# A change to a kernel

A Trainium2 kernel in raw Bass. Each change is traced through the code before it is run; then its result is given, and at the end why.

## The inputs

From the reference program:

~~~python
kernel_name = 'mk_prb_d2_jaxref_r8_0c3c84'
~~~

The reference program's inputs, by name, type and shape:

~~~text
L0_attn_x: float32 [8, 512, 128]
L0_attn_Q: float32 [64, 128, 16]
L0_attn_K: float32 [64, 128, 16]
L0_attn_V: float32 [64, 128, 16]
L0_attn_W: float32 [128, 64, 16]
L0_ffn_router_weight: float32 [32, 128]
L0_ffn_e_score_bias: float32 [32]
L0_ffn_gate_up_proj: float32 [32, 128, 128]
L0_ffn_down_proj: float32 [32, 128, 64]
L0_ffn_shared_gate_w: float32 [128, 128]
L0_ffn_shared_up_w: float32 [128, 128]
L0_ffn_shared_down_w: float32 [128, 128]
L1_attn_norm_w: float32 [128]
L1_attn_Wq: float32 [128, 128]
L1_attn_Wk: float32 [128, 64]
L1_attn_Wv: float32 [128, 64]
L1_attn_Wo: float32 [128, 128]
L1_attn_gate: float32 []
L1_attn_log_temperature: float32 []
L1_ffn_qweights: int32 [6, 128, 128]
L1_ffn_scales: float32 [6, 128, 8]
L1_ffn_biases: float32 [6, 128]
L1_ffn_lora_a: float32 [6, 32, 128]
L1_ffn_lora_b: float32 [6, 128, 32]
L1_ffn_ln_gamma: float32 [3, 128]
L1_ffn_ln_beta: float32 [3, 128]
~~~

## The kernel

This version passes the check below. Parts that the changes do not touch are left out, as marked.

~~~python
from contextlib import ExitStack
import concourse.bass as bass
from concourse import mybir
F32 = mybir.dt.float32
F32R = mybir.dt.float32r
BF16 = mybir.dt.bfloat16
I32 = mybir.dt.int32
U32 = mybir.dt.uint32
ACT = mybir.ActivationFunctionType
ALU = mybir.AluOpType
AX = mybir.AxisListType.X
P = 128
B, T, D = 8, 512, 128
TILES = T // P
H0, DQ = 16, 64
PAIRS = H0 // 2
E, I, TOPK = 32, 64, 6
# ... lines 18 to 20 left out
R, GROUP, NLIN = 32, 16, 6
BLOCKS = NLIN // 2
# ... lines 23 to 31 left out
G = 4
ROUNDS0 = B * PAIRS
# ... lines 34 to 37 left out
NCH = len(CHUNKS)
SCORE_BANK = [0, 2, 4]
SCORE_COL = {3: 0, 2: 0, 0: 384, 1: 0}
TURNS = 5
VHALVES = H0 * DQ // 512
# ... lines 43 to 61 left out
def build(nc, a, out_dram):
    with ExitStack() as ctx:
# ... lines 64 to 91 left out
        lin = sb("lin", [P, NLIN, D])
        bias_col = sb("bias_col", [P, NLIN])
        bias_bf = sb("bias_bf", [P, NLIN, D], BF16)
        bias_on = sb("bias_on", [P, P], BF16)
        ln_g = sb("ln_g", [P, BLOCKS])
        ln_b = sb("ln_b", [P, BLOCKS])
        ident = sb("ident", [P, P])
# ... lines 99 to 109 left out
        mneg = sb("mneg", [P, 2 * TILES])
# ... lines 111 to 133 left out
        spread = crow[:, 0, :].rearrange("p (t d) -> p t d", d=D)
# ... lines 135 to 154 left out
        qw = flat_crow[:, 0:NLIN * D].rearrange("p (n d) -> p n d", n=NLIN).bitcast(I32)
        qs = flat_crow[:, NLIN * D:2 * NLIN * D].rearrange("p (n d) -> p n d", n=NLIN)
        wf = flat_crow[:, 0:NLIN * D].rearrange("p (n d) -> p n d", n=NLIN)
        bias_raw = flat_rrow[:, 0:NLIN * D].rearrange("p (n d) -> p n d", n=NLIN)
        la, lb = (flat_pt[0:R, k * NLIN * D:(k + 1) * NLIN * D].rearrange("p (n d) -> p n d", n=NLIN) for k in (0, 1))
        lora = lin[:, :, :].rearrange("p i o -> p (i o)")
# ... lines 161 to 164 left out
        ht = [room[g][:, T:2 * T] for g in range(G)]
        gt = [room[g][:, 2 * T:3 * T] for g in range(G)]
# ... lines 167 to 173 left out
        bank = [psum[:, i, :] for i in range(8)]
        TURN_BANK0 = [7, 2, 3, 5, 4]
        TURN_BANK0_FIRST = [6, 2, 3, 5, 4]
        def turn_bank(n, s):
            return bank[(TURN_BANK0 if n % PAIRS else TURN_BANK0_FIRST)[s]]
# ... lines 179 to 185 stand in the diff
            return bank[7]
        WEIGHTS_BANK = bank[6]
        UNIT_BANKS = [bank[0:2], bank[2:4]]
        def qk_banks(n):
            if n < ROUNDS0 and n % PAIRS < 3:
                return [(bank[4], bank[5]), (bank[6], bank[5]), (bank[7], bank[6])][n % PAIRS]
            if n >= ROUNDS0 and (n - ROUNDS0) % G == 1:
                return bank[4], bank[5]
# ... lines 194 to 199 stand in the diff
            return (bank[0], bank[2]) if half else (bank[6], bank[3])
        def copied1(n):
            return ROUNDS0 + n - n // G
        x_loaded = [sem(f"x_loaded{i}") for i in range(B)]
# ... lines 204 to 241 left out
        qk_lo_ready = sem("qk_lo_ready")
# ... lines 243 to 251 left out
        scored1 = [sem(f"scored1_{c}") for c in range(NCH)]
        max1_ready = [sem(f"max1_ready{c}") for c in range(NCH)]
        exp1_done = [[sem(f"exp1_done{c}{h}") for h in range(2)] for c in range(NCH)]
        turned1 = [sem(f"turned1_{s}") for s in range(TURNS)]
        pt1_ready = [sem(f"pt1_ready{s}") for s in range(TURNS)]
# ... lines 257 to 279 left out
        x1_ready = sem("x1_ready")
# ... lines 281 to 295 left out
        gt_ready = sem("gt_ready")
        f_done = sem("f_done")
        h_ready = sem("h_ready")
        ffn_done = sem("ffn_done")
        ffn_ready = sem("ffn_ready")
# ... lines 301 to 304 left out
            return n * NCH + c + 1
        exp_count = max_count
        def score_bank(n, c):
            return SCORE_BANK[c]
# ... lines 309 to 315 stand in the diff
            return pt1 if k % 2 else pt
        block = ctx.enter_context(nc.Block())
        x_v = a["x"].rearrange("b (t p) d -> b p t d", p=P)
        out_v = out_dram.rearrange("b (t p) d -> b p t d", p=P)
        GROUPS = B // G
# ... lines 321 to 344 left out
        w1_loads += [(qs[g * GROUP:(g + 1) * GROUP, :, :], a["qs"][g, :, :].partition_broadcast(GROUP)) for g in range(D // GROUP)]
        W1_LOADS = 16 * len(w1_loads)
        @block.sync
        def _(sp):
# ... lines 349 to 408 left out
            for half in range(2):
                t = slice(half * TILES // 2, (half + 1) * TILES // 2)
                sp.wait_ge(rows_ready, B + half)
# ... lines 412 to 414 left out
        def _(pool):
# ... lines 416 to 434 left out
            for half in range(2):
                s = slice(half * TILES // 2, (half + 1) * TILES // 2)
                pool.wait_ge(var_ready, half + 1)
# ... lines 438 to 440 left out
            def spread_sums1(n):
                pool.wait_ge(rinv_ready, ROUNDS0 + 2 * n + 2)
# ... lines 443 to 445 left out
                pool.tensor_copy(spread[:, :, :].rearrange("p t (h m) -> p t h m", h=H1),
                                 heads.unsqueeze(3).to_broadcast([P, TILES, H1, HD1])).then_inc(spread_ready, 1)
# ... lines 448 to 480 left out
            def second_layer_weights():
# ... lines 482 to 487 left out
                pool.tensor_tensor(lin[:, :, :], lin[:, :, :], wf, ALU.add).then_inc(lin_ready, 1)
# ... lines 489 to 510 left out
            for q in range(GROUPS):
                n0 = q * G
                def inv_sqrt(k, g):
                    s = slice((n0 + g) * TILES, (n0 + g + 1) * TILES)
                    pool.wait_ge(var1_ready, (q * BLOCKS + k) * G + g + 1)
                    setup.step(pool.tensor_tensor(rstd[:, s], var[:, s], mhalf[:, s], ALU.pow))
                    pool.tensor_tensor(nmr[:, s], nmean[:, s], rstd[:, s], ALU.mult).then_inc(nmr_ready, 1)
                def add_rows1(g):
                    pool.wait_ge(tr1_done[g], q + 1)
                    pool.tensor_tensor(xn1[g], xn1[g], x_all[:, n0 + g, :, :], ALU.add).then_inc(xr_ready[g], 1)
                def inv_norms(g, half):
                    c = slice(half * TILES // 2 * (H1 + KV1), (half + 1) * TILES // 2 * (H1 + KV1))
                    pool.wait_ge(ss1_ready, n0 + g + 1)
                    pool.tensor_tensor(rn1[:, g, c], ss1[:, g, c], mhalf[:, 0:TILES // 2 * (H1 + KV1)], ALU.pow).then_inc(rn1_ready, 1)
                def norm_qk(g):
                    pool.wait_ge(rn1_ready, 2 * (n0 + g) + 2)
                    rn = rn1[:, g, :].rearrange("p (t h) -> p t h", t=TILES)
                    setup.step(pool.tensor_tensor(rn[:, :, 0:H1], rn[:, :, 0:H1], temp1[:, 1:2].unsqueeze(1).to_broadcast([P, TILES, H1]), ALU.mult))
                    qv = qkv1[g][:, :, 0:H1 * HD1].rearrange("p t (h d) -> p t h d", d=HD1)
                    kv = qkv1[g][:, :, H1 * HD1:QK].rearrange("p t (h d) -> p t h d", d=HD1)
                    pool.tensor_tensor(qv, qv, rn[:, :, 0:H1].unsqueeze(3).to_broadcast([P, TILES, H1, HD1]), ALU.mult)
                    kn_v = kn1[g].rearrange("p t (h r d) -> p t h r d", r=H1 // KV1, d=HD1)
                    for r in range(H1 // KV1):
                        last = pool.tensor_tensor(kn_v[:, :, :, r, :], kv,
                                                  rn[:, :, H1:H1 + KV1].unsqueeze(3).to_broadcast([P, TILES, KV1, HD1]), ALU.mult)
                    last.then_inc(qkn_ready, 1)
# ... lines 537 to 543 left out
                if q == 0:
# ... lines 545 to 547 left out
                    inv_norms(0, 0)
                    inv_sqrt(1, 0)
                    inv_norms(0, 1)
                else:
                    add_rows1(2)
                    inv_norms(0, 0)
                    inv_sqrt(0, 3)
                    inv_norms(0, 1)
                    inv_sqrt(1, 0)
                inv_sqrt(1, 1)
                norm_qk(0)
                inv_sqrt(1, 2)
                inv_sqrt(1, 3)
                inv_norms(1, 0)
# ... lines 562 to 571 stand in the diff
                    norm_qk(g)
                for g in range(G):
                    spread_sums1(n0 + g)
                    if q == 0 and 0 < g < G - 1:
# ... lines 576 to 581 left out
        def _(act):
# ... lines 583 to 591 left out
            for half in range(2):
                c = slice(half * T // 2, (half + 1) * T // 2)
                act.wait_ge(tr_done, half + 1)
                act.activation(xt_hi[:, 0, c], bank[4 + half][:, 0:T // 2], ACT.Copy).then_inc(xt_hi_ready, 1)
# ... lines 596 to 602 left out
            def second_layer_weights():
# ... lines 604 to 608 left out
                act.activation(lora[:, 512:NLIN * D], bank[5][:, 0:NLIN * D - 512], ACT.Copy).then_inc(lora_taken, 1)
# ... lines 610 to 631 left out
            def take_values(b, fills):
                for f in fills:
                    t, half = f // VHALVES, f % VHALVES
                    act.wait_ge(v_done, b * FILLS + f + 1)
                    act.activation(v_all[:, t, half * 512:(half + 1) * 512], bank[4 + f % 2], ACT.Copy).then_inc(v_taken, 1)
# ... lines 637 to 645 left out
            def exps1(k, c, h):
                act.wait_ge(max1_ready[c], k + 1)
                if k:
                    act.wait_ge(turned1[4 if c == 2 else 2 * c + h], k)
                if c == 0 and k >= 2:
                    act.wait_ge(rinv_ready, ROUNDS0 + k - 1)
                for t in CHUNKS[c]:
                    w, o, s = P * (t + 1), SCORE_COL[t], slice(h * TILES + t, h * TILES + t + 1)
                    last = act.activation(probs[:, h * HALF + PROB[t]:h * HALF + PROB[t] + w], bank[score_bank1(k, c) + h][:, o:o + w],
                                          ACT.Exp, bias=mneg[:, s], accum_out=rsum[:, k % 2, s])
                last.then_inc(exp1_done[c][h], 1)
            def take_tile1_1(k):
                act.wait_ge(turned1[4], k + 1)
                act.activation(turned_rows1(k)[:, :, 0:2, 1, :], turn_bank1(k, 4).rearrange("p (h j q) -> p h j q", h=2, q=P), ACT.Copy).then_inc(pt1_ready[4], 1)
            def take_sums1(n):
                act.wait_ge(sums_turned, n + 1)
                act.wait_ge(y_divided, ROUNDS0 + n)
                act.activation(rrow[:, 0, :], SUMS, ACT.Copy).then_inc(rrow_ready, 1)
# ... lines 664 to 688 left out
            def first_layer(b):
# ... lines 690 to 725 left out
                for u in range(UNITS):
# ... lines 727 to 729 left out
                    if b == B - 1:
                        if u in ROWS1_AFTER:
                            act.wait_ge(y_done, ROUNDS0)
# ... lines 733 to 749 left out
            def take_ht(q, g, first=0):
                act.wait_ge(tr1_done[g], q + 1)
                act.activation(ht[g], bank[first + g], ACT.Copy).then_inc(ht_ready[g], 1)
# ... lines 753 to 765 left out
            for q in range(GROUPS):
                n0 = q * G
                def take_qkv1(g):
                    act.wait_ge(qkv1_done, n0 + g + 1)
                    act.wait_ge(x1_rstd_ready, n0 + g + 1)
                    o = psum[:, 6:8, :].rearrange("p b n -> p (b n)")
                    for t in range(TILES):
                        k = (n0 + g) * TILES + t
                        last = act.activation(qkv1[g][:, t, :], o[:, t * QKV1:(t + 1) * QKV1], ACT.Copy, scale=rsmall[:, 0, k:k + 1])
                    last.then_inc(qkv1_ready, 1)
                def norm(k, g):
                    act.wait_ge(nmr_ready, (q * BLOCKS + k) * G + g + 1)
# ... lines 778 to 780 left out
                def gelu(k, g):
                    act.wait_ge(znt_done, (q * BLOCKS + k) * G + g + 1)
                    act.activation(gt[g], bank[4 + g % 2], ACT.Gelu, scale=ln_g[:, k:k + 1], bias=ln_b[:, k:k + 1]).then_inc(gt_ready, 1)
                if q == 0:
# ... lines 785 to 790 left out
                    take_ht(q, 3)
                    take_qkv1(0)
                else:
                    take_ht(q, 2)
                    norm(0, 0)
                    gelu(0, 0)
                    norm(0, 1)
                    take_qkv1(0)
# ... lines 799 to 806 stand in the diff
                norm(1, 0)
                take_qkv1(3)
                gelu(1, 0)
                norm(1, 1)
                gelu(1, 1)
                round_q(ROUNDS0 + n0, 1.0)
# ... lines 813 to 816 left out
                round_k(ROUNDS0 + n0)
# ... lines 818 to 826 left out
                def copy_y1(g):
                    act.wait_ge(y_done, ROUNDS0 + n0 + g + 1)
                    act.activation(y1t[g], bank[6], ACT.Copy).then_inc(y_ready, 1)
                exps1(2 * n0, 0, 0)
# ... lines 831 to 836 stand in the diff
                    if g:
# ... lines 838 to 849 stand in the diff
                    take_tile1_1(ka)
                    exps1(kb, 1, 0)
                    exps1(kb, 1, 1)
                    exps1(kb, 2, 0)
                    exps1(kb, 2, 1)
                    if g + 1 < G:
                        exps1(kb + 1, 0, 0)
# ... lines 857 to 868 stand in the diff
            chain = Chain(dve, dve_chain, 0)
            def stats0(b):
                dve.wait_ge(x_loaded[b], 16)
# ... lines 872 to 874 left out
            def variances0(b):
# ... lines 876 to 879 left out
                dve.tensor_scalar(var[:, s], mv[:, s, 1], EPS, None, ALU.add).then_inc(var_ready, 1)
# ... lines 881 to 899 left out
            def over_experts(v):
                return v.unsqueeze(2).to_broadcast([P, TILES, E])
            sm, ri = route_sum[:, 0, :], route_sum[:, 1, :]
            chosen = corr[:, :, 0:E]
            def take_logits(b):
# ... lines 905 to 909 left out
                dve.tensor_tensor(rl[:, :, :], rl[:, :, :], lg[:, :, 0, :], ALU.add).then_inc(logits_taken, 1)
                dve.wait_ge(logits_taken, b + 1)
                chain.step(dve.tensor_reduce(sm, rl[:, :, :], AX, ALU.max, negate=True))
                dve.tensor_tensor(rl[:, :, :], rl[:, :, :], over_experts(sm), ALU.add).then_inc(rl_ready, 1)
            def route_probabilities(b):
                dve.wait_ge(rexp_done, b + 1)
                chain.step(dve.tensor_reduce(sm, rexp[:, :, :], AX, ALU.add))
# ... lines 917 to 954 left out
            def rest_q(n, scale):
                dve.wait_ge(qk_hi_ready, n * 2 + 1)
                dve.scalar_tensor_tensor(qk_lo[:, n % 2, 0, :], qk_banks(n)[0], scale, qk_hi[:, n % 2, 0, :].bitcast(F32),
                                         ALU.mult, ALU.subtract).then_inc(qk_lo_ready, 1)
            def rest_k(n):
                dve.wait_ge(qk_hi_ready, n * 2 + 2)
                dve.tensor_tensor(qk_lo[:, n % 2, 1, :], qk_banks(n)[1], qk_hi[:, n % 2, 1, :].bitcast(F32), ALU.subtract).then_inc(qk_lo_ready, 1)
# ... lines 962 to 976 left out
            def take_turned1(k, steps):
                for s in steps:
                    dve.wait_ge(turned1[s], k + 1)
                    dve.tensor_copy(turned_rows1(k)[:, s % 2, :, 3 - s // 2, :], turn_bank1(k, s).rearrange("p (j q) -> p j q", q=P)).then_inc(pt1_ready[s], 1)
            def row_maxima1(k, c):
                dve.wait_ge(scored1[c], k + 1)
                for t in CHUNKS[c]:
                    b, o = score_bank1(k, c), SCORE_COL[t]
                    last = dve.tensor_reduce(mneg_h[:, :, t], psum[:, b:b + 2, o:o + P * (t + 1)], AX, ALU.max, negate=True)
                last.then_inc(max1_ready[c], 1)
            def invert_sums1(k):
                if k % 2 == 0 and k:
                    dve.wait_ge(spread_ready, k // 2)
                for c in range(NCH):
                    for h in range(2):
                        dve.wait_ge(exp1_done[c][h], k + 1)
                dve.reciprocal(rinv1[:, k % 2 * 2 * TILES:(k % 2 + 1) * 2 * TILES], rsum[:, k % 2, :]).then_inc(rinv_ready, 1)
            def first_variances(half):
# ... lines 995 to 998 left out
                dve.tensor_scalar(var[:, s], mv[:, s, 1], EPS, None, ALU.add).then_inc(var_ready, 1)
# ... lines 1000 to 1004 left out
            for half in range(2):
                c = slice(half * T // 2, (half + 1) * T // 2)
                dve.wait_ge(xt_hi_ready, half + 1)
                dve.tensor_tensor(xt_lo[:, 0, c], bank[4 + half][:, 0:T // 2], xt_hi[:, 0, c].bitcast(F32), ALU.subtract).then_inc(xt_lo_ready, 1)
# ... lines 1009 to 1026 left out
            def add_rows(b):
                dve.wait_ge(acc_turned, b + 1)
                x = x_all[:, b, :, :].rearrange("p t d -> p (t d)")
                dve.tensor_tensor(x, x, rows_bank(b), ALU.add).then_inc(x1_ready, 1)
# ... lines 1031 to 1074 left out
            def row_stats(b, src, out_sem):
# ... lines 1076 to 1083 left out
                dve.tensor_scalar(var[:, s], mv[:, s, 1], EPS, None, ALU.add).then_inc(out_sem, 1)
# ... lines 1085 to 1092 left out
            def stats1(q, k, g):
                dve.wait_ge(lin_done, (q * BLOCKS + k) * G + g + 1)
                row_stats(q * G + g, rows(bank[g]), var1_ready)
            for g in range(G - 1):
                stats1(0, 0, g)
            norm_rows1(0, G - 1)
            for q in range(GROUPS):
                n0 = q * G
                def square_qk(g):
                    dve.wait_ge(qkv1_ready, n0 + g + 1)
                    chain.step(dve.tensor_tensor(sq1[g], qkv1[g][:, :, 0:QK], qkv1[g][:, :, 0:QK], ALU.mult))
                    chain.step(dve.tensor_reduce(ss1[:, g, :].rearrange("p (t h) -> p t h", t=TILES), sq1[g].rearrange("p t (h d) -> p t h d", d=HD1), AX, ALU.add))
                    dve.tensor_scalar(ss1[:, g, :], ss1[:, g, :], EPS_L2 * EPS_L2, None, ALU.max).then_inc(ss1_ready, 1)
                def add_hidden(k, g):
                    dve.wait_ge(f_done, (q * (BLOCKS - 1) + k) * G + g + 1)
                    dve.scalar_tensor_tensor(ht[g], bank[g], bias_col[:, 2 * k + 1:2 * k + 2], ht[g], ALU.add, ALU.add).then_inc(h_ready, 1)
                def take_ffn(g):
# ... lines 1110 to 1116 stand in the diff
                square_qk(0)
                if q:
                    stats1(q, 0, 3)
                add_hidden(0, 1)
                stats1(q, 1, 0)
                square_qk(1)
                add_hidden(0, 2)
                stats1(q, 1, 1)
                square_qk(2)
                add_hidden(0, 3)
# ... lines 1127 to 1132 stand in the diff
                stats1(q, 2, 1)
                add_hidden(1, 2)
                rest_k(ROUNDS0 + n0)
                add_hidden(1, 3)
# ... lines 1137 to 1148 stand in the diff
                    dve.wait_ge(rows_done, n0 + g + 1)
                    dve.tensor_tensor(x_all[:, n0 + g, :, :].rearrange("p t d -> p (t d)"), rows1_bank(g), xn1[g].rearrange("p t d -> p (t d)"),
                                      ALU.add).then_inc(rows_ready, 1)
                for g in range(G):
                    ka = 2 * (n0 + g)
                    kb = ka + 1
                    if g:
                        take_turned1(ka - 1, [2])
# ... lines 1157 to 1174 stand in the diff
                    elif q + 1 < GROUPS:
                        dve.wait_ge(rows_ready, n0 + 1)
# ... lines 1177 to 1184 stand in the diff
                    if q == 0 and 0 < g < G - 1:
                        b = B - 3 + g
                        dve.wait_ge(x1_ready, b + 1)
                        row_stats(b, x_all[:, b, :, :], x1_var_ready)
                take_turned1(2 * (n0 + G) - 1, [2])
                if q + 1 < GROUPS:
                    dve.wait_ge(rows_ready, n0 + 2)
                    norm_rows1(n0 + G, 1)
                if q + 1 == GROUPS:
                    dve.wait_ge(rrow_ready, n0 + G)
                    halves = [slice(h * T // 2, (h + 1) * T // 2) for h in range(2)]
                    for h, c in enumerate(halves):
                        dve.wait_ge(y_done, ROUNDS0 + n0 + G + h)
                        dve.tensor_tensor(y1t[G - 1][:, c], last_banks(h)[0][:, c], rrow[:, 0, c], ALU.mult).then_inc(y_divided, 1)
                    x, past = (v.rearrange("p t d -> p (t d)") for v in (x_all[:, B - 1, :, :], xn1[G - 1]))
                    for h, c in enumerate(halves):
                        dve.wait_ge(rows_done, n0 + G + h)
                        dve.tensor_tensor(x[:, c], last_banks(h)[1][:, c], past[:, c], ALU.add).then_inc(rows_ready, 1)
                    break
# ... lines 1204 to 1214 stand in the diff
                    dve.wait_ge(rows_ready, n0 + G)
                    norm_rows1(n0 + G, G - 1)
                    stats1(q + 1, 0, 2)
        @block.tensor
        def _(pe):
            mm = nc.tensor.matmul
            K = dict(skip_group_check=True)
            def transpose_rows(dst, src):
                for t in range(TILES):
                    last = nc.tensor.transpose(dst[:, t * P:(t + 1) * P], src[:, t, :], ident[:, :])
                return last
            pe.wait_ge(ident_ready, 1)
            def keep_at_work(times):
                for _ in range(times):
                    mm(bank[0][:, 0:P], ident[:, :], ident[:, :], start=True, stop=True)
            keep_at_work(WARM)
            def add_lora():
                pe.wait_ge(lora_loaded, 16 * len(lora_loads))
                o = psum[:, 4:6, :].rearrange("p b n -> p (b n)")
                for i in range(NLIN):
                    last = mm(o[:, i * D:(i + 1) * D], la[:, i, :], lb[:, i, :], start=True, stop=True)
# ... lines 1236 to 1241 left out
            def project_values(b, fills):
                for f in fills:
                    t, half = f // VHALVES, f % VHALVES
                    if f >= 2:
                        pe.wait_ge(v_taken, b * FILLS + f - 1)
                    else:
                        pe.wait_ge(qk_lo_ready, b * PAIRS * 2 + f + 1)
# ... lines 1249 to 1251 left out
                    w = [v[:, 2, half * n:(half + 1) * n, :].rearrange("p n m -> p (n m)") for v in (wqkv_hi, wqkv_lo)]
                    split_matmul(nc, bank[4 + f % 2], (xt_hi[:, b % 2, c], xt_lo[:, b % 2, c]), w, True, True).then_inc(v_done, 1)
            ROWS0 = [slice(0, DQ), slice(DQ, 2 * DQ)]
            def score_products(rnd, c, masked=False):
                hi, lo = qk_hi[:, rnd % 2, :, :], qk_lo[:, rnd % 2, :, :]
                for i, t in enumerate(CHUNKS[c]):
                    w, o = P * (t + 1), SCORE_COL[t]
                    qs_, ks = slice(t * P, (t + 1) * P), slice(0, w)
                    for n, (ql, kl) in enumerate(((hi, hi), (hi, lo), (lo, hi))):
                        for h, r in enumerate(ROWS0):
                            ins = mm(bank[score_bank(rnd, c) + h][:, o:o + w], ql[r, 0, qs_], kl[r, 1, ks], start=i == 0 and n == 0 and not masked, stop=masked, **K)
# ... lines 1263 to 1283 left out
            def tile_products1(k, c, t):
                product1(k, c, t, 0)
                product1(k, c, t, 1)
                return product1(k, c, t, 2)
# ... lines 1288 to 1295 left out
            def masks1(k, c, first=False):
                return masks(score_bank1(k, c), c, first)
            def turn1(k, s):
                blocks(turn_bank1(k, s), s).then_inc(turned1[s], 1)
# ... lines 1300 to 1312 left out
            def turn_sums0(b):
                pe.wait_ge(rinv_ready, (b + 1) * PAIRS)
                pe.wait_ge(pt_ready, (b + 1) * PAIRS * (TURNS - 1))
                nc.tensor.transpose(SUMS[0:PAIRS * 2 * TILES, 0:P], rinv0[:, :], ident[:, :]).then_inc(rinv0_turned, 1)
# ... lines 1317 to 1341 left out
            def unit_down(b, u):
# ... lines 1343 to 1349 left out
                split_matmul(nc, ACC, (down_hi[:, u, :], down_lo[:, u, :]), (hm_hi[u % 3], hm_lo[u % 3]), u == 0, False, **K).then_inc(down_done, 1)
# ... lines 1351 to 1355 left out
            def turn_acc(b):
                pe.wait_ge(acc_copied, b + 1)
                for t in range(TILES):
                    last = nc.tensor.transpose(rows_bank(b)[:, t * P:(t + 1) * P], acc_cols[:, t * P:(t + 1) * P], ident[:, :])
                last.then_inc(acc_turned, 1)
            def turn_rows(q, g, first=0):
                pe.wait_ge(row1_ready[g], q + 1)
                transpose_rows(bank[first + g], xn1[g]).then_inc(tr1_done[g], 1)
# ... lines 1364 to 1385 left out
            def turn_weights(b):
                pe.wait_ge(comb_ready, b + 1)
                nc.tensor.transpose(WEIGHTS_BANK[:, 0:P], rexp[:, :, :].rearrange("p t e -> p (t e)"), ident[:, :]).then_inc(combt_done, 1)
# ... lines 1389 to 1391 left out
            def score_group(n):
# ... lines 1393 to 1402 left out
                if p < PAIRS - 1:
                    pe.wait_ge(qk_lo_ready, (n + 1) * 2 + 2)
# ... lines 1405 to 1415 left out
            def slot(n):
# ... lines 1417 to 1427 left out
                if p == PAIRS - 1:
                    if b:
                        pe.wait_ge(x1_ready, b)
# ... lines 1431 to 1450 left out
            def first_head(b):
# ... lines 1452 to 1458 left out
                pe.wait_ge(qk_lo_ready, n * 2 + 2)
# ... lines 1460 to 1469 left out
            def units(b):
# ... lines 1471 to 1482 left out
                for u in range(2, UNITS):
                    project_unit(b, u)
                    if b < B - 1:
# ... lines 1486 to 1493 left out
                        if b == 0 and u == LORA_AFTER:
                            pe.wait_ge(qk_lo_ready, PAIRS * 2 + 2)
# ... lines 1496 to 1498 left out
                    elif u in TURN1_AFTER:
# ... lines 1500 to 1502 left out
                        if g == 2:
                            pe.wait_ge(y_ready, ROUNDS0)
# ... lines 1505 to 1525 left out
            def lin_in(q, k, g):
                if k:
                    pe.wait_ge(h_ready, (q * (BLOCKS - 1) + k - 1) * G + g + 1)
# ... lines 1529 to 1546 left out
            for q in range(GROUPS):
                n0 = q * G
                def turn_q(g):
                    pe.wait_ge(qkn_ready, n0 + g + 1)
                    transpose_rows(qk_banks(ROUNDS0 + n0 + g)[0], qkv1[g][:, :, 0:H1 * HD1]).then_inc(qk_done, 1)
                def turn_k(g):
                    transpose_rows(qk_banks(ROUNDS0 + n0 + g)[1], kn1[g]).then_inc(qk_done, 1)
                def weigh_batch(g):
                    v1 = (H1 + KV1) * HD1
                    for s in range(TURNS):
                        pe.wait_ge(pt1_ready[s], 2 * (n0 + g) + 2)
                    weigh_values(bank[6],
                                 [((pt, pt1)[j][:, h, :, :, :], lambda k, c=v1 + j * HD1: qkv1[g][:, k, c:c + HD1]) for j in range(2) for h in range(2)], HD1)
                def weigh_last(g):
                    v1 = (H1 + KV1) * HD1
                    for s in range(TURNS):
                        pe.wait_ge(pt1_ready[s], 2 * (n0 + g) + 2)
                    heads = [((pt, pt1)[j][:, h, :, :, :], v1 + j * HD1) for j in range(2) for h in range(2)]
                    for half in range(2):
                        Y = last_banks(half)[0]
                        for k in range(2 * half + 2):
                            lo, hi = max(k, 1, 2 * half), 2 * half + 2
                            for i, (rows_t, c) in enumerate(heads):
                                last = mm(Y[i * HD1:(i + 1) * HD1, lo * P:hi * P], qkv1[g][:, k, c:c + HD1], rows_t[:, k, lo:hi, :].rearrange("p t q -> p (t q)"),
                                          start=(k == 0), stop=(k == 2 * half + 1), tile_position=(0, i * HD1), **K)
                        if half == 0:
                            for i, (rows_t, c) in enumerate(heads):
                                last = mm(Y[i * HD1:(i + 1) * HD1, 0:P], qkv1[g][:, 0, c:c + HD1], rows_t[:, 3, 2, :], start=False, stop=True,
                                          tile_position=(0, i * HD1), **K)
                        last.then_inc(y_done, 1)
                def project_qkv(g):
# ... lines 1578 to 1580 left out
                    elif q == 0:
                        pe.wait_ge(acc_copied, B)
                    else:
                        pe.wait_ge(y_divided, ROUNDS0 + n0)
                        pe.wait_ge(rows_ready, n0 - 1)
                    o = psum[:, 6:8, :].rearrange("p b n -> p (b n)")
                    for t in range(TILES):
                        last = mm(o[:, t * QKV1:(t + 1) * QKV1], ht[g][:, t * P:(t + 1) * P], wqkv1[:, :], start=True, stop=True)
                    last.then_inc(qkv1_done, 1)
                def turn_norm(k, g):
                    if g > 1:
                        pe.wait_ge(gt_ready, (q * BLOCKS + k) * G + g - 1)
                    elif k:
                        pe.wait_ge(gt_ready, (q * BLOCKS + k - 1) * G + g + 3)
                    elif q and g:
                        pe.wait_ge(rrow_ready, n0)
                    for t in range(TILES):
                        pe.wait_ge(zn_ready, ((q * BLOCKS + k) * G + g) * TILES + t + 1)
                        last = nc.tensor.transpose(bank[4 + g % 2][:, t * P:(t + 1) * P], zn[g][:, t, :], ident[:, :])
# ... lines 1600 to 1614 stand in the diff
                    turn_norm(0, 1)
                    turn_norm(0, 2)
                    turn_rows(q, 3)
                    project_qkv(0)
                    lin_out(0, 0)
                    lin_in(q, 0, 3)
                else:
                    project_qkv(0)
                    lin_out(0, 0)
                    turn_norm(0, 1)
                    turn_rows(q, 3)
# ... lines 1626 to 1629 left out
                lin_out(0, 1)
                lin_in(q, 1, 0)
                project_qkv(2)
                lin_out(0, 2)
# ... lines 1634 to 1636 left out
                lin_out(0, 3)
                turn_norm(1, 0)
                lin_in(q, 1, 2)
                lin_out(1, 0)
                lin_in(q, 1, 3)
# ... lines 1642 to 1650 stand in the diff
                lin_out(1, 2)
                lin_out(1, 3)
                def output_rows(g, n0=n0):
                    pe.wait_ge(rrow_ready, n0 + g + 1)
                    pe.wait_ge(y_divided, ROUNDS0 + n0 + g + 1)
                    for t in range(TILES):
                        c = slice(t * P, (t + 1) * P)
                        last = mm(rows1_bank(g)[:, c], y1t[g][:, c], wo1[:, :], start=True, stop=True)
                    last.then_inc(rows_done, 1)
                def last_rows(g):
                    for half in range(2):
                        pe.wait_ge(y_divided, ROUNDS0 + n0 + g + 1 + half)
                        for t in range(2 * half, 2 * half + 2):
                            c = slice(t * P, (t + 1) * P)
                            last = mm(last_banks(half)[1][:, c], y1t[g][:, c], wo1[:, :], start=True, stop=True)
                        last.then_inc(rows_done, 1)
                lin_in(q, 2, 2)
                lin_in(q, 2, 3)
                turn_norm(2, 0)
                turn_norm(2, 1)
# ... lines 1671 to 1708 stand in the diff
                    masks1(k, 1, True)
                    for h in range(2):
                        pe.wait_ge(exp1_done[0][h], k + 1)
                    products_beside(k).then_inc(scored1[1], 1)
                    pe.wait_ge(pt1_ready[2], k)
                    pe.wait_ge(pt1_ready[4], k)
                    tile_products1(k, 2, 1)
                    masks1(k, 2).then_inc(scored1[2], 1)
                    masks1(k + 1, 0).then_inc(scored1[0], 1)
                    if g + 1 < G:
                        pe.wait_ge(qk_lo_ready, (ROUNDS0 + n0 + g + 1) * 2 + 1)
                    weigh_batch(g - 1)
                    pe.wait_ge(exp1_done[1][1], k + 1)
                    turn1(k, 1)
                    if g + 1 < G:
                        pe.wait_ge(qk_lo_ready, (ROUNDS0 + n0 + g + 1) * 2 + 2)
                    else:
                        pe.wait_ge(rows_ready, n0 + g - 1)
                    turn1(k, 3)
                    pe.wait_ge(exp1_done[1][0], k + 1)
                    turn1(k, 0)
                    for h in range(2):
                        pe.wait_ge(exp1_done[2][h], k + 1)
# ... lines 1732 to 1739 stand in the diff
                        if g:
                            for h in range(2):
                                pe.wait_ge(exp1_done[0][h], k + 1)
                        else:
                            pe.wait_ge(pt1_ready[2], k)
                            pe.wait_ge(pt1_ready[3], k)
                        products_beside(k).then_inc(scored1[1], 1)
                    else:
                        tile_products1(k, 1, 2)
                        tile_products1(k, 1, 0).then_inc(scored1[1], 1)
                    if g:
                        pe.wait_ge(pt1_ready[2], k)
# ... lines 1752 to 1758 stand in the diff
                        masks1(k + 1, 0).then_inc(scored1[0], 1)
                    if g:
                        pe.wait_ge(pt1_ready[3], k)
                        turn1(k - 1, 4)
                        pe.wait_ge(y_ready, copied1(n0 + g - 1))
                    for h in range(2):
                        pe.wait_ge(exp1_done[0][h], k + 1)
                    turn1(k, 0)
# ... lines 1767 to 1775 stand in the diff
                        pe.wait_ge(pt1_ready[0], k + 1)
                        turn_q(g + 2)
                    pe.wait_ge(exp1_done[1][1], k + 1)
                    turn1(k, 3)
# ... lines 1780 to 1790 stand in the diff
                    turn1(k, 2)
                for g in range(G):
                    k = 2 * (n0 + g)
                    if g:
                        even_pair(k, g)
# ... lines 1796 to 1809 stand in the diff
                    lin_in(q + 1, 0, 2)
                else:
                    weigh_last(G - 1)
                    last_rows(G - 1)
def kernel(**inputs):
# ... lines 1815 to 1819 left out
    def heads_first(w):
        return w.transpose(1, 2, 0).reshape(D, H0 * DQ)
    gu = g["L0_ffn_gate_up_proj"].reshape(E // 2, 2, 2, I, D)
    gu = gu.transpose(4, 0, 2, 1, 3).reshape(D, E // 2, 2 * P)
    shared = _np.concatenate([g["L0_ffn_shared_gate_w"], g["L0_ffn_shared_up_w"]], 0).T.reshape(D, 1, 2 * P)
    dn = g["L0_ffn_down_proj"].transpose(0, 2, 1).reshape(E // 2, P, D).transpose(1, 0, 2)
    shared_dn = g["L0_ffn_shared_down_w"].T.reshape(P, 1, D)
    lay = {
        "x": g["L0_attn_x"],
        "wqkv": _np.concatenate([heads_first(g[f"L0_attn_{n}"]) for n in "QKV"], 1),
        "w_out0": g["L0_attn_W"].transpose(2, 1, 0).reshape(PAIRS, P, D).transpose(1, 0, 2),
# ... lines 1831 to 1835 left out
        "norm_w": g["L1_attn_norm_w"].reshape(D, 1),
# ... lines 1837 to 1854 left out
    out = nc.dram_tensor("out_rows", (B, T, D), F32, kind="ExternalOutput").ap()
# ... lines 1856 to 1858 left out
~~~

## The check

Each version is built for the chip and then run in the instruction-level simulator with its race detector on. The run must end, and the outputs must be finite and agree with the reference within bounds. A version can fail by a data race, a semaphore race, a deadlock, NaN or inf, wrong values, a read of memory that it has not written, or a refusal by the build. The simulator fills memory that was never written with NaN and refuses most reads of bytes that still belong to an earlier tile. The race detector takes semaphore waits and drains, with what follows from them, as order. Queue order serves between TensorE's matmuls and transposes, except in the row-tile case below; on another engine it does not order a compute instruction's write after an earlier compute instruction's read, whatever the distance. It also counts as data races, when nothing orders them, two engines on one PSUM bank and 32-partition quadrant, reads included; two matmuls from different row tiles of one tiling mode into one bank and quadrant; and two Pool instructions in which different Q7 cores both read or both write the same 16 partitions, the cores being counted from each operand's start partition. A wait on an engine's compute instruction covers its earlier compute instructions. Most reads of SBUF or PSUM bytes last written under another tensor's name are refused, padding included.

## Change 1, to the kernel above

~~~diff
--- before.py
+++ after.py
@@ -179,7 +179,7 @@
         def turn_bank1(k, s):
             if k % 2:
                 return bank[[6, 2, 4, 3, 5][s]]
-            return bank[([2, 3, 4, 7, 7] if k % (2 * G) else [2, 3, 0, 1, 7])[s]]
+            return bank[([2, 3, 4, 7, 7] if k % (2 * G) else [4, 5, 0, 1, 7])[s]]
         SUMS = bank[5]
         ACC = bank[7]
         def rows_bank(b):
@@ -194,6 +194,8 @@
             return bank[6], bank[7]
         def logits_bank(b):
             return bank[5] if b else bank[7]
+        def ffn_bank(g):
+            return bank[7] if g == G - 1 else bank[g]
         def rows1_bank(g):
             return bank[3] if g == G - 1 else bank[7]
         def last_banks(half):
@@ -309,7 +311,7 @@
         def score_bank1(k, c):
             if k % (2 * G) == 0:
                 return [6, 0, 6][c]
-            return 4 if k % (2 * G) == 1 and c == 0 else SCORE_BANK[c]
+            return 2 if k % (2 * G) == 1 and c == 0 else SCORE_BANK[c]
         def turn_count(n, s):
             return n * TURNS + s + 1
         def turned_rows1(k):
@@ -562,10 +564,10 @@
                 add_rows1(3)
                 inv_sqrt(2, 0)
                 inv_sqrt(2, 1)
+                inv_norms(1, 1)
+                norm_qk(1)
                 inv_sqrt(2, 2)
                 inv_sqrt(2, 3)
-                inv_norms(1, 1)
-                norm_qk(1)
                 for g in range(2, G):
                     inv_norms(g, 0)
                     inv_norms(g, 1)
@@ -799,8 +801,11 @@
                     take_ht(q, 3)
                     norm(0, 2)
                     gelu(0, 1)
+                if q:
+                    take_qkv1(1)
                 gelu(0, 2)
-                take_qkv1(1)
+                if q == 0:
+                    take_qkv1(1)
                 norm(0, 3)
                 take_qkv1(2)
                 gelu(0, 3)
@@ -831,6 +836,8 @@
                 exps1(2 * n0, 0, 1)
                 round_q(ROUNDS0 + n0 + 1, 1.0)
                 round_k(ROUNDS0 + n0 + 1)
+                exps1(2 * n0, 1, 1)
+                exps1(2 * n0, 1, 0)
                 for g in range(G):
                     ka = 2 * (n0 + g)
                     kb = ka + 1
@@ -838,12 +845,16 @@
                         take_tile1_1(ka - 1)
                         if g + 1 < G:
                             round_k(ROUNDS0 + n0 + g + 1)
-                    exps1(ka, 1, 1)
-                    exps1(ka, 1, 0)
-                    exps1(ka, 2, 0)
-                    exps1(ka, 2, 1)
+                    if g:
+                        exps1(ka, 1, 1)
+                        exps1(ka, 1, 0)
+                        exps1(ka, 2, 0)
+                        exps1(ka, 2, 1)
                     exps1(kb, 0, 1)
                     exps1(kb, 0, 0)
+                    if g == 0:
+                        exps1(ka, 2, 0)
+                        exps1(ka, 2, 1)
                     if g:
                         copy_y1(g - 1)
                         take_sums1(n0 + g - 1)
@@ -857,12 +868,12 @@
                         exps1(kb + 1, 0, 1)
                     if g + 2 < G:
                         round_q(ROUNDS0 + n0 + g + 2, 1.0)
+                if q + 1 < GROUPS:
+                    take_ht(q + 1, 0)
                 take_tile1_1(2 * (n0 + G) - 1)
+                take_sums1(n0 + G - 1)
                 if q + 1 < GROUPS:
                     load_table(ACT.Gelu)
-                    take_ht(q + 1, 0)
-                take_sums1(n0 + G - 1)
-                if q + 1 < GROUPS:
                     take_ht(q + 1, 1)
         @block.vector
         def _(dve):
@@ -1110,7 +1121,7 @@
                     dve.wait_ge(ffn_done, n0 + g + 1)
                     dve.wait_ge(xr_ready[g], q + 1)
                     x = xn1[g].rearrange("p t d -> p (t d)")
-                    dve.tensor_tensor(x, x, bank[g], ALU.add).then_inc(ffn_ready, 1)
+                    dve.tensor_tensor(x, x, ffn_bank(g), ALU.add).then_inc(ffn_ready, 1)
                 add_hidden(0, 0)
                 if q == 0:
                     stats1(q, 0, 3)
@@ -1127,6 +1138,8 @@
                 stats1(q, 1, 2)
                 add_hidden(1, 0)
                 stats1(q, 1, 3)
+                if q == 0:
+                    add_rows(B - 1)
                 add_hidden(1, 1)
                 stats1(q, 2, 0)
                 rest_q(ROUNDS0 + n0, 1.0)
@@ -1137,12 +1150,11 @@
                 stats1(q, 2, 2)
                 stats1(q, 2, 3)
                 row_maxima1(2 * n0, 0)
+                square_qk(3)
                 take_ffn(0)
                 take_ffn(1)
-                square_qk(3)
                 row_maxima1(2 * n0, 1)
                 take_ffn(2)
-                take_ffn(3)
                 rest_q(ROUNDS0 + n0 + 1, 1.0)
                 rest_k(ROUNDS0 + n0 + 1)
                 def add_attention(g, n0=n0):
@@ -1157,18 +1169,21 @@
                         if g + 1 < G:
                             rest_q(ROUNDS0 + n0 + g + 1, 1.0)
                         row_maxima1(ka, 1)
-                    row_maxima1(ka, 2)
+                    if g:
+                        row_maxima1(ka, 2)
+                        if g + 1 < G:
+                            rest_k(ROUNDS0 + n0 + g + 1)
+                    row_maxima1(kb, 0)
+                    take_turned1(ka, [1, 0])
+                    take_turned1(ka, [2, 3] if g else [3, 2])
                     if g == 0:
-                        take_turned1(ka, [1, 0])
-                    elif g + 1 < G:
-                        rest_k(ROUNDS0 + n0 + g + 1)
-                    row_maxima1(kb, 0)
-                    if g:
-                        take_turned1(ka, [1, 0])
-                    take_turned1(ka, [2, 3] if g else [3, 2])
-                    invert_sums1(ka)
+                        row_maxima1(ka, 2)
+                    else:
+                        invert_sums1(ka)
                     row_maxima1(kb, 1)
                     row_maxima1(kb, 2)
+                    if g == 0:
+                        invert_sums1(ka)
                     take_turned1(kb, [0])
                     if g + 1 < G:
                         row_maxima1(kb + 1, 0)
@@ -1177,8 +1192,8 @@
                         norm_rows1(n0 + G, 0)
                     if g:
                         add_attention(g - 1)
-                    elif q == 0:
-                        add_rows(B - 1)
+                    else:
+                        take_ffn(G - 1)
                     take_turned1(kb, [1])
                     invert_sums1(kb)
                     take_turned1(kb, [3])
@@ -1204,11 +1219,11 @@
                 if q + 1 < GROUPS:
                     dve.wait_ge(rows_ready, n0 + G - 1)
                     norm_rows1(n0 + G, G - 2)
-                    stats1(q + 1, 0, 0)
                 dve.wait_ge(y_done, ROUNDS0 + n0 + G)
                 dve.wait_ge(rrow_ready, n0 + G)
                 dve.tensor_tensor(y1t[G - 1], bank[6], rrow[:, 0, :], ALU.mult).then_inc(y_divided, 1)
                 if q + 1 < GROUPS:
+                    stats1(q + 1, 0, 0)
                     stats1(q + 1, 0, 1)
                 add_attention(G - 1)
                 if q + 1 < GROUPS:
@@ -1600,15 +1615,17 @@
                     last.then_inc(znt_done, 1)
                 def lin_out(k, g):
                     pe.wait_ge(gt_ready, (q * BLOCKS + k) * G + g + 1)
-                    if k < BLOCKS - 1:
-                        mm(bank[g], lin[:, 2 * k + 1, :], gt[g], start=True, stop=True).then_inc(f_done, 1)
-                        return
-                    mm(bank[g], bias_on[0:96, :], bias_bf[0:96, NLIN - 1, :].unsqueeze(1).to_broadcast([96, TILES, D]), start=True, stop=False, **K)
-                    for t in range(TILES):
+                    mm(bank[g], lin[:, 2 * k + 1, :], gt[g], start=True, stop=True).then_inc(f_done, 1)
+                def last_out(g, half):
+                    pe.wait_ge(gt_ready, (q * BLOCKS + BLOCKS - 1) * G + g + 1)
+                    if half == 0:
+                        mm(ffn_bank(g), bias_on[0:96, :], bias_bf[0:96, NLIN - 1, :].unsqueeze(1).to_broadcast([96, TILES, D]), start=True, stop=False, **K)
+                    for t in range(half * TILES // 2, (half + 1) * TILES // 2):
                         c = slice(t * P, (t + 1) * P)
-                        mm(bank[g][:, c], ht[g][:, c], ident[:, :], is_transpose=True, start=False, stop=False, **K)
-                        last = mm(bank[g][:, c], gt[g][:, c], lin[:, NLIN - 1, :], start=False, stop=True, **K)
-                    last.then_inc(ffn_done, 1)
+                        mm(ffn_bank(g)[:, c], ht[g][:, c], ident[:, :], is_transpose=True, start=False, stop=False, **K)
+                        last = mm(ffn_bank(g)[:, c], gt[g][:, c], lin[:, NLIN - 1, :], start=False, stop=True, **K)
+                    if half:
+                        last.then_inc(ffn_done, 1)
                 turn_norm(0, 0)
                 if q == 0:
                     project_out(B - 1, 3).then_inc(acc_done, 1)
@@ -1642,9 +1659,13 @@
                 turn_norm(1, 1)
                 pe.wait_ge(qkv1_ready, n0 + G)
                 turn_q(0)
+                if q == 0:
+                    turn_acc(B - 1)
                 lin_in(q, 2, 0)
                 lin_out(1, 1)
                 turn_norm(1, 2)
+                if q == 0:
+                    pe.wait_ge(x1_ready, B)
                 turn_k(0)
                 lin_in(q, 2, 1)
                 turn_norm(1, 3)
@@ -1671,38 +1692,37 @@
                 pe.wait_ge(qk_lo_ready, (ROUNDS0 + n0) * 2 + 2)
                 tile_products1(2 * n0, 0, 3)
                 masks1(2 * n0, 0).then_inc(scored1[0], 1)
-                lin_out(2, 0)
-                lin_out(2, 1)
+                last_out(0, 0)
+                last_out(0, 1)
                 turn_norm(2, 2)
+                last_out(1, 0)
                 turn_norm(2, 3)
+                last_out(1, 1)
+                last_out(2, 0)
                 for g in range(2):
                     pe.wait_ge(ffn_ready, n0 + g + 1)
                 masks1(2 * n0, 1, True)
                 tile_products1(2 * n0, 1, 2)
                 tile_products1(2 * n0, 1, 0).then_inc(scored1[1], 1)
-                lin_out(2, 2)
+                last_out(2, 1)
+                pe.wait_ge(gt_ready, (q * BLOCKS + BLOCKS) * G)
                 turn_q(1)
-                lin_out(2, 3)
                 turn_k(1)
                 for h in range(2):
                     pe.wait_ge(exp1_done[0][h], 2 * n0 + 1)
                 tile_products1(2 * n0, 2, 1)
                 masks1(2 * n0, 2).then_inc(scored1[2], 1)
                 def first_pair(k):
-                    for g in range(2, G):
-                        pe.wait_ge(ffn_ready, n0 + g + 1)
+                    pe.wait_ge(ffn_ready, n0 + 3)
+                    tile_products1(k + 1, 0, 3)
+                    masks1(k + 1, 0).then_inc(scored1[0], 1)
+                    pe.wait_ge(qk_lo_ready, (ROUNDS0 + n0 + 1) * 2 + 2)
                     turn1(k, 1)
                     turn1(k, 0)
-                    pe.wait_ge(qk_lo_ready, (ROUNDS0 + n0 + 1) * 2 + 2)
-                    tile_products1(k + 1, 0, 3)
-                    masks1(k + 1, 0).then_inc(scored1[0], 1)
                     pe.wait_ge(exp1_done[1][1], k + 1)
+                    pe.wait_ge(exp1_done[1][0], k + 1)
                     turn1(k, 3)
-                    pe.wait_ge(exp1_done[1][0], k + 1)
                     turn1(k, 2)
-                    for h in range(2):
-                        pe.wait_ge(exp1_done[2][h], k + 1)
-                    turn1(k, 4)
                 def even_pair(k, g):
                     pe.wait_ge(pt1_ready[1], k)
                     pe.wait_ge(pt1_ready[3], k)
@@ -1732,8 +1752,12 @@
                     turn1(k, 2)
                     turn_sums1(n0 + g - 1)
                 def odd_pair(k, g):
-                    pe.wait_ge(pt1_ready[0], k)
-                    pe.wait_ge(pt1_ready[1], k)
+                    if g:
+                        pe.wait_ge(pt1_ready[0], k)
+                        pe.wait_ge(pt1_ready[1], k)
+                    else:
+                        for h in range(2):
+                            pe.wait_ge(exp1_done[0][h], k + 1)
                     masks1(k, 1, True)
                     if g + 1 < G:
                         pe.wait_ge(qk_lo_ready, (ROUNDS0 + n0 + g + 1) * 2 + 2)
@@ -1752,7 +1776,10 @@
                         pe.wait_ge(rrow_ready, n0 + g)
                     else:
                         for h in range(2):
-                            pe.wait_ge(exp1_done[0][h], k + 1)
+                            pe.wait_ge(exp1_done[2][h], k)
+                        turn1(k - 1, 4)
+                        pe.wait_ge(pt1_ready[0], k)
+                        pe.wait_ge(pt1_ready[1], k)
                     tile_products1(k, 2, 1)
                     masks1(k, 2).then_inc(scored1[2], 1)
                     if g + 1 < G:
@@ -1767,9 +1794,10 @@
                     if g:
                         pe.wait_ge(pt1_ready[4], k)
                         output_rows(g - 1)
-                    elif q == 0:
+                    else:
                         pe.wait_ge(pt1_ready[4], k)
-                        turn_acc(B - 1)
+                        last_out(G - 1, 0)
+                        last_out(G - 1, 1)
                     pe.wait_ge(exp1_done[1][0], k + 1)
                     turn1(k, 1)
                     if g + 2 < G:
@@ -1780,11 +1808,11 @@
                     if g + 2 < G:
                         if g:
                             pe.wait_ge(rows_ready, n0 + g)
-                        elif q == 0:
-                            pe.wait_ge(x1_ready, B)
                         else:
-                            pe.wait_ge(pt1_ready[4], k)
+                            pe.wait_ge(ffn_ready, n0 + G)
                         turn_k(g + 2)
+                    if g == G - 1 and q + 1 < GROUPS:
+                        turn_rows(q + 1, 0)
                     for h in range(2):
                         pe.wait_ge(exp1_done[2][h], k + 1)
                     turn1(k, 4)
@@ -1796,14 +1824,12 @@
                     else:
                         first_pair(k)
                     odd_pair(k + 1, g)
-                if q + 1 < GROUPS:
-                    turn_rows(q + 1, 0)
                 pe.wait_ge(pt1_ready[4], 2 * (n0 + G))
                 turn_sums1(n0 + G - 1)
                 if q + 1 < GROUPS:
+                    weigh_batch(G - 1)
                     turn_rows(q + 1, 1)
                     lin_in(q + 1, 0, 0)
-                    weigh_batch(G - 1)
                     turn_rows(q + 1, 2)
                     lin_in(q + 1, 0, 1)
                     output_rows(G - 1)
~~~

### Trace

1. Diff inventory, in order.
- `turn_bank1`: for k%8==0, slices 0 and 1 move to banks 4 and 5.
- `ffn_bank`: group 3 uses bank 7.
- `score_bank1`: for k%8==1, c0 moves to banks 2/3.
- Pool: `norm_qk(1)` goes ahead of `inv_sqrt(2,2)` and `inv_sqrt(2,3)`.
- ACT: for q=1, `take_qkv1(1)` goes before `gelu(0,2)`. The exps of the first pair are reordered. `take_ht(q+1,0)` goes before `take_tile1_1`, and `take_sums1` before the table load.
- DVE: `add_rows(B-1)` and `square_qk(3)` are earlier, `take_ffn(3)` later. `row_maxima1(ka,2)` and `invert_sums1(ka)` are later for g=0. `stats1(q+1,0,0)` comes after the y multiply.
- PE: `lin_out(2,·)` becomes `last_out` in halves. `turn_acc` is earlier. `first_pair`, `odd_pair` and the group tail are reordered.

2. Does the early `turn_acc` (bank 7) collide? Before it PE waits `qkv1_ready, n0 + G`, so ACT has read banks 6:8. `turn_q(0)` writes bank 6 only. DVE `add_rows` reads bank 7, and `turn_k(0)` into bank 7 follows `pe.wait_ge(x1_ready, B)`. DVE reaches `add_rows` after `stats1(0,1,3)`, whose `lin_in(q,1,3)` precedes `turn_acc` on PE. `add_hidden(1,1)` comes after it on DVE, and `lin_out(1,1)` after `turn_acc` on PE. No cycle.

3. Could q=1 `take_qkv1(1)` block `gelu(0,2)`? The PE lines 1626 to 1629 with `project_qkv(1)` are left out. `lin_out(0,2)` is printed after them. A `turn_norm(0,3)` ahead of the projection would already hang the earlier order, since `norm(0,3)` followed `take_qkv1(1)`. No printed wait on `gelu(0,2)` precedes the projection.

4. Pool: `norm_qk(1)` needs `ss1_ready` n0+2, from `square_qk(1)`, which stands before `stats1(q,1,1)` on DVE. It depends on nothing in block 2. The address of `kn1[1]` is left out; `norm_qk(0)` already runs during block 1.

5. `last_out`, q=0. Half 0 opens bank g with `start=True` over all 512 columns; half 1 adds. Between the halves of g=2 only banks 0/1 are written, so bank 2's bits stand. `ffn_done` rises once per g, in order 0,1,2,3. Banks 0/1 are taken for c1 scores after `ffn_ready` 2. DVE order is `row_maxima1(0,0)`, `square_qk(3)`, `take_ffn(0)`, `take_ffn(1)`, each fed by earlier PE work. `turn_q(1)` and `turn_k(1)` write banks 4/5 after `gt_ready` 12, so every gelu has read them.

6. `first_pair(0)`. `ffn_ready` 3 frees bank 2. Bank 3 was last read by `norm(2,3)`, which precedes gelu(2,3), covered by `gt_ready` 12. Then (1,0) scores fill 2/3. `qk_lo_ready` (64+1)*2+2 shows `rest_q` and `rest_k` are done with banks 4/5, and ACT's rounding came before them. So `turn1(0,1)`→5 and `turn1(0,0)`→4 are free; probabilities c0 were waited for before the c2 product. Both `exp1_done[1]` waits precede `turn1(0,3)`→1 and `turn1(0,2)`→0, whose banks held c1 scores.

7. mneg reuse: `row_maxima1(1,0)` writes columns t=3. `scored1[0]` for k=1 comes after PE waited `exp1_done[0][h]` ≥ 1, so the old readers are finished. `row_maxima1(1,1)` follows `take_turned1(0,[3,2])`, hence both c1 exps. `row_maxima1(1,2)` needs `scored1[2]`=2, issued after `exp1_done[2][h]` ≥ 1.

8. `odd_pair(1,0)`: c0 and c1 now both use banks 2/3, c0 filling all 512 columns. `masks1(1,1,True)` follows waits `exp1_done[0][h]` ≥ 2. ACT reaches `exps1(1,0,·)` right after `exps1(0,1,·)`; it needs `turned1[0]`, `turned1[1]` ≥ 1 and `max1_ready[0]` ≥ 2, all supplied earlier on PE and DVE. `products_beside` also fills 0/1 after `pt1_ready[2]`, `pt1_ready[3]` ≥ 1.

9. Is there a ring through c2 of k=0? PE waits `exp1_done[2][h]` ≥ 1; ACT needs `max1_ready[2]`; DVE `row_maxima1(0,2)` follows only the four `take_turned1(0)` steps, and their transposes are issued. It closes. `turn1(0,4)` writes bank 7 after both c2 exps. `tile_products1(1,2,1)` writes 4/5 after `pt1_ready[0]` and `pt1_ready[1]` ≥ 1. DVE then passes `row_maxima1(1,1)`, `row_maxima1(1,2)` and `invert_sums1(0)`. `exps1(2,0,0)` waits `rinv_ready` ≥ 65, supplied there, so rsum slot 0 is safe.

10. Bank 7 again: `pt1_ready[4]` ≥ 1 shows ACT has copied slice 4, then `last_out(3,·)` writes. DVE `take_ffn(3)` follows `row_maxima1(2,0)`, whose mark PE gave before. `turn_k(2)` into 7 waits `ffn_ready` n0+4. `turn_q(2)` into 6 waits `pt1_ready[0]` ≥ 2. Might gt[3] or ht[3] be overwritten in the longer life? `norm_qk(3)` and `square_qk(3)` were never held behind the old product. The layout lines are left out; the printed views place ht and gt in `room[g]`, and no printed write to them intervenes.

11. Middle trip g=1: DVE order reduces to the old one, even banks stay [2,3,4,7,7], and k=3 keeps c0 in 0/1.

12. Tail q=0, k=7: `turn_rows(1,0)` writes bank 0. Its scores (7,0) were read before `exp1_done[0]` ≥ 8, already waited for. `row1_ready[0]` comes through DVE `norm_rows1(4,0)`, which waits `rows_ready` 1, given by `add_attention(0)`. ACT `take_ht(1,0)` precedes `take_tile1_1(7)`; PE likewise issues `turn_rows` before `turn1(7,4)`. The orders agree.

13. `weigh_batch(3)` takes bank 6 after all `pt1_ready[s]` ≥ 8, `turn1(7,0)` included; `y_ready` was waited for earlier. DVE needs `y_done`, then `rrow_ready` 4. ACT supplies that after `turn_sums1`, whose bank 5 was freed by `pt1_ready[4]` ≥ 8. `turn_rows(1,2)` needs `norm_rows1(·,2)`, placed before the multiply. `output_rows(3)` follows the multiply. `stats1(1,0,0)` later leaves bank 0 untouched, since `lin_out(0,0)` needs its result.

14. Second group, k=8 and 9: c0 exps wait `rinv_ready` ≥ 71 and ≥ 72, reached by inverts 6 and 7. `rows1_bank(3)`, bank 3, is read before `rows_ready` 4, long before (9,0). The q=1 end skips `turn_rows`.

15. Weighing: no fault follows from the printed lines. The riskiest new access is c1 of k=1 over c0 in banks 2/3; it is closed by the moved `pe.wait_ge(exp1_done[0][h], k + 1)`. Next is `last_out(3)` in bank 7, closed by `pt1_ready[4]` and `ffn_ready, n0 + G`. The remaining risk is in the unseen layout and PE lines 1626 to 1629. The forecast is a pass.

Verdict before the run: it passes the check (chance of passing: 83 in 100).

### Result

The version passed the check.

## Why change 1 passed

A near version failed with a data race:

~~~text
RaceCondition: Single-core race (core 0)
WRITE(mneg) without proper synchronization with prior op READ(mneg) which is Activation instruction #1279, but this WRITE is only synchronized with Activation instructions through #1278.
Prior Instruction I-4097 : ACT Activation wait:S[max1_ready2]>=1 out=[dt.float32@probs_set+1024:[[2560, 128], [1, 256]], dt.float32@rsum_set+1:[[16, 128], [1, 1]]] in=[dt.float32@psum_set+3072:[[4096, 128], [1, 256]], dt.float32@mneg_set+1:[[8, 128], [1, 1]], 1, 0] func=ActivationFunctionType.Exp  update:S[exp1_done20]++1
[cut]
~~~

From that version to this one:

~~~diff
--- before.py
+++ after.py
@@ -565,8 +565,8 @@
                 inv_sqrt(2, 0)
                 inv_sqrt(2, 1)
+                inv_norms(1, 1)
+                norm_qk(1)
                 inv_sqrt(2, 2)
                 inv_sqrt(2, 3)
-                inv_norms(1, 1)
-                norm_qk(1)
                 for g in range(2, G):
                     inv_norms(g, 0)
@@ -1220,9 +1220,9 @@
                     dve.wait_ge(rows_ready, n0 + G - 1)
                     norm_rows1(n0 + G, G - 2)
-                    stats1(q + 1, 0, 0)
                 dve.wait_ge(y_done, ROUNDS0 + n0 + G)
                 dve.wait_ge(rrow_ready, n0 + G)
                 dve.tensor_tensor(y1t[G - 1], bank[6], rrow[:, 0, :], ALU.mult).then_inc(y_divided, 1)
                 if q + 1 < GROUPS:
+                    stats1(q + 1, 0, 0)
                     stats1(q + 1, 0, 1)
                 add_attention(G - 1)
@@ -1776,4 +1776,7 @@
                         pe.wait_ge(rrow_ready, n0 + g)
                     else:
+                        for h in range(2):
+                            pe.wait_ge(exp1_done[2][h], k)
+                        turn1(k - 1, 4)
                         pe.wait_ge(pt1_ready[0], k)
                         pe.wait_ge(pt1_ready[1], k)
@@ -1786,8 +1789,4 @@
                         turn1(k - 1, 4)
                         pe.wait_ge(y_ready, copied1(n0 + g - 1))
-                    else:
-                        for h in range(2):
-                            pe.wait_ge(exp1_done[2][h], k)
-                        turn1(k - 1, 4)
                     for h in range(2):
                         pe.wait_ge(exp1_done[0][h], k + 1)
~~~

The tightest spot is the reuse of `mneg` across the first pair. For g = 0, ACT now runs `exps1(kb, 0, 1)` and `exps1(kb, 0, 0)` before the c = 2 exps of ka. DVE's `row_maxima1(1,2)` rewrites the t = 1 columns those exps read as bias. Its only order after them is `dve.wait_ge(scored1[c], k + 1)`, a mark PE gives from `masks1(k, 2)`. This version has PE wait `pe.wait_ge(exp1_done[2][h], k)` before issuing that mask.

In the near version those waits and `turn1(k - 1, 4)` stood after the mask. Its message names the reader: a wait on `max1_ready2` at 1, an update of `exp1_done20`, `mneg_set+1` and `psum_set+3072` (bank 6), which is `exps1(0,2,0)`. The writer is likely `row_maxima1(1,2)`. The write was ordered only through #1278, likely `exps1(1,0,0)`, which `pe.wait_ge(exp1_done[0][h], k + 1)` covers. The exp at #1279 comes right after it.

The deciding rule is the stated check: waits, with what follows from them, make order. The kernel before the change had the same waits in `first_pair`, ahead of the k = 1 mask.

On a chip. No chip run of this version is shown, and a pass in the simulator leaves that open.

The trace in hindsight. The forecast was right. Step 7 decided it: `scored1[2]` = 2 comes after `exp1_done[2][h]` ≥ 1, exactly what the near version lacked. Step 15 ranked c1 over c0 in banks 2/3 first instead; that closure is also sound.

Step 9 is false in "follows only the four `take_turned1(0)` steps": `row_maxima1(kb, 0)` also stands before it in the g = 0 trip. Its mark comes from `first_pair` ahead of the turns, so the ring still closes.

Steps 3, 4, 8 and 10 leaned on left-out lines: the PE lines before `lin_out(0, 1)`, the address of `kn1`, the body of `products_beside` and the room layout. The pass settles these for the simulator.

To carry over. When exps of a later pair are moved ahead of an earlier chunk's exps, check for each shared bias column that the next maxima's semaphore chain includes the completion of the last exp that reads it.
